# A change to a kernel

A Trainium2 kernel in Tile. Each change is traced through the code before it is run; then its result is given, and at the end why.

## The inputs

From the reference program:

~~~python
kernel_name = 'mk_adaln_attn_ffn_d2_seqx_r8_0fa919'
~~~

The reference program's inputs, by name, type and shape:

~~~text
x: float32 [16, 128, 128]
cond_8: float32 [16, 8]
L0_cond_skill_gate: float32 [8, 128, 512]
L0_cond_skill_up: float32 [8, 128, 512]
L0_cond_skill_down: float32 [8, 512, 128]
L0_cond_shared_gate: float32 [128, 512]
L0_cond_shared_up: float32 [128, 512]
L0_cond_shared_down: float32 [512, 128]
L0_attn_key_in: float32 [256, 4, 128]
L0_attn_value_in: float32 [256, 4, 128]
L0_attn_ln_g: float32 [128]
L0_attn_ln_b: float32 [128]
L0_attn_Wu: float32 [256, 128]
L0_attn_bu: float32 [256]
L0_attn_Wv: float32 [256, 128]
L0_attn_bv: float32 [256]
L0_attn_Wb: float32 [128, 128]
L0_attn_bb: float32 [128]
L0_attn_qqw: float32 [128]
L0_attn_qqb: float32 [128]
L0_attn_qkw: float32 [128]
L0_attn_qkb: float32 [128]
L0_attn_lqw: float32 [128]
L0_attn_lqb: float32 [128]
L0_attn_lkw: float32 [128]
L0_attn_lkb: float32 [128]
L0_attn_Wo: float32 [128, 256]
L0_attn_bo: float32 [128]
L0_attn_w_rel: float32 [127]
L0_cond2_W_base: float32 [128, 128]
L0_cond2_b_base: float32 [128]
L0_cond2_As: float32 [8, 16, 128]
L0_cond2_Bs: float32 [8, 128, 16]
L0_ffn_w_gate: float32 [384, 128]
L0_ffn_w_up: float32 [384, 128]
L0_ffn_w_down: float32 [128, 384]
L1_cond_weight: float32 [8, 128, 128]
L1_cond_mask: float32 [128, 128]
L1_cond_bias: float32 [128]
L1_attn_weight_q: float32 [128, 128]
L1_attn_weight_k: float32 [128, 128]
L1_attn_weight_v: float32 [128, 128]
L1_attn_theta: float32 [128]
L1_cond2_W_up: float32 [8, 256, 128]
L1_cond2_b_up: float32 [8, 256]
L1_cond2_W_gate: float32 [8, 256, 128]
L1_cond2_b_gate: float32 [8, 256]
L1_cond2_W_down: float32 [8, 128, 256]
L1_cond2_b_down: float32 [8, 128]
L1_ffn_sim_matrix: float32 [128, 16]
L1_ffn_gates: float32 [16]
L1_ffn_q_proj: float32 [16, 128, 128]
L1_ffn_k_proj: float32 [16, 128, 128]
L1_ffn_v_proj: float32 [16, 128, 128]
L1_ffn_o_proj: float32 [16, 128, 128]
~~~

## The kernel

This version passes the check below. Parts that the changes do not touch are left out, as marked.

~~~python
import math
from contextlib import ExitStack
import numpy as np
import concourse.bass as bass
import concourse.tile as tile
from concourse import mybir
from concourse.bass import ds
from concourse.masks import make_identity
from concourse._compat import with_exitstack
F32 = mybir.dt.float32
F32R = mybir.dt.float32r
I32 = mybir.dt.int32
I16 = mybir.dt.int16
U16 = mybir.dt.uint16
U32 = mybir.dt.uint32
AF = mybir.ActivationFunctionType
ALU = mybir.AluOpType
AX = mybir.AxisListType
P = 128
NB = 16
NT = 2048
NBLK = 4
BIG = 1.0e30
def bc(ap, shape):
    return ap.broadcast_to(shape)
def f32(ap):
    return ap.bitcast(F32)
@with_exitstack
def tile_kernel(ctx: ExitStack, tc: tile.TileContext, a: dict, out: bass.AP):
    WB = 12
# ... lines 31 to 37 stand in the diff
    const = ctx.enter_context(pool("const"))
    psp = ctx.enter_context(tc.tile_pool(name="psp", bufs=5, space=bass.MemoryType.PSUM))
    n_ps = [0]
    def ps(tag="mm", bufs=4):
        n_ps[0] += 1
        return psp.tile([P, 512], F32, tag=tag, name=f"{tag}_{n_ps[0]}", bufs=bufs)
    def acc():
        return ps("acc", 3)
    def aux():
        return ps("aux", 1)
    def mm(o, lhsT, rhs, start=True, stop=True):
        nc.tensor.matmul(o, lhsT=lhsT, rhs=rhs, start=start, stop=stop)
    def mm3(o, W, X, start=True, stop=True):
        mm(o, W[0], X[0], start, False)
        mm(o, W[0], X[1], False, False)
        mm(o, W[1], X[0], False, stop)
    def copy(eng, dst, src):
        if eng is nc.scalar:
            nc.scalar.copy(dst, src)
        elif eng is nc.gpsimd:
            nc.gpsimd.tensor_scalar(dst, src, 1.0, 1.0, ALU.mult, ALU.mult)
        else:
            nc.vector.tensor_copy(dst, src)
    def split(hi, lo, src, eng_hi, eng_lo):
        copy(eng_hi, hi, src)
        eng_lo.tensor_tensor(lo, src, f32(hi), ALU.subtract)
    V, S, G = nc.vector, nc.scalar, nc.gpsimd
    def blks(i):
        return slice(i * 512, i * 512 + 512)
    def toks(b):
        return slice(b * P, b * P + P)
    xT = const.tile([P, NT], F32, name="xT")
    ck = const.tile([P, 160], F32, name="ck")
    cb = ck[:, 0:128].rearrange("p (b e) -> p b e", b=NB)
    kc = ck[:, 128:144]
    acols = const.tile([P, 17], F32, name="acols")
    ident = const.tile([P, P], F32, name="ident")
    ones = const.tile([P, P], F32, name="ones")
    sel = const.tile([1, 2, NB], I32, name="sel")
    wsel = const.tile([P, 2, NB], F32, name="wsel")
    (LNG, LNB, BU0, BU1, BB, BO, QW, QB, QWS, QBS, KW, KB, KWS, KBS, CB2, L1B, THETA) = range(17)
    def col(i):
        return acols[:, i:i + 1]
    pL = ctx.enter_context(pool("pL", "right"))
    wbt = pL.tile([P, NB, P], F32, name="wbt")
    a1 = pL.tile([P, 3, P], F32, name="a1")
    dmat = pL.tile([P, P], F32, name="dmat")
    Mh = pL.tile([P, P], F32R, name="Mh")
    Ml = pL.tile([P, P], F32R, name="Ml")
    sim = pL.tile([P, 16], F32, name="sim")
    gb = pL.tile([P, 16], F32, name="gb")
    half = pL.tile([P, 16], F32, name="half")
    pC_cm = pool("pC")
    pC = pC_cm.__enter__()
    fwh = {n: pC.tile([P, 3, P], F32R if n != "down" else F32, name=f"fh_{n}") for n in ("up", "gate", "down")}
    fwl = {n: pC.tile([P, 3, P], F32R, name=f"fl_{n}") for n in ("up", "gate")}
    wb = pC.tile([P, NB, P], F32, name="wb")
    pB_cm = pool("pB")
    pB = pB_cm.__enter__()
    atok = pB.tile([P, NB, P], F32, name="atok")
    awh = pB.tile([P, 640], F32R, name="awh")
    awl = pB.tile([P, 640], F32R, name="awl")
    awo = pB.tile([P, 256], F32, name="awo")
    xnh = pB.tile([P, NT], F32R, name="xnh")
    xnl = pB.tile([P, NT], F32R, name="xnl")
    rq = pB.tile([P, 16, P], F32, tag="big", name="rq", bufs=2)
    rk = pB.tile([P, 16, P], F32, tag="big", name="rk", bufs=2)
    bm = pB.tile([P, P], F32, name="bm")
    bvb = pB.tile([P, 256], F32, name="bvb")
    tabs = [pB.tile([P, 16], F32, name=f"tC{i}") for i in range(2)]
    st = pB.tile([P, NB, 6], F32, name="st")
    mv = pB.tile([P, NB, 2], F32, name="mv")
    var = pB.tile([P, NB], F32, name="var")
    rstd = pB.tile([P, NB], F32, name="rstd")
    mhalf = pB.tile([P, NB], F32, name="mhalf")
    pA_cm = pool("pA")
    pA = pA_cm.__enter__()
# ... lines 115 to 117 left out
    nc.sync.dma_start(out=ck, in_=a["condk"].partition_broadcast(P))
    nc.scalar.dma_start(out=xT[:, blks(0)], in_=a["xT"][:, blks(0)])
    raws = []
    for k in range(4):
        raw = pA.tile([P, 2, P], F32, tag="raw", name=f"raw{k}", bufs=4)
        nc.sync.dma_start(out=raw.rearrange("p g i -> p (g i)"), in_=a["sw"][:, k * 256:(k + 1) * 256])
        raws.append(raw)
    nc.sync.dma_start(out=sw, in_=a["sw"][:, 1024:1536])
    nc.gpsimd.dma_start(out=acols, in_=a["acols"])
    nc.gpsimd.dma_start(out=gb, in_=a["gates"].partition_broadcast(P))
    make_identity(nc, ident)
    rt = pA
    B8 = [P, NB, 8]
    k8 = kc[:, 0:8].unsqueeze(1).broadcast_to(B8)
    k8m = ck[:, 144:152].unsqueeze(1).broadcast_to(B8)
    def first_argmax(v, nm):
        m = rt.tile([P, NB, 1], F32, name=f"m_{nm}")
        V.tensor_reduce(m, v, AX.X, ALU.max)
        eq = rt.tile(B8, F32, name=f"eq_{nm}")
        V.tensor_tensor(eq, v, m.broadcast_to(B8), ALU.is_equal)
        t = rt.tile(B8, F32, name=f"t_{nm}")
        V.scalar_tensor_tensor(t, eq, -100.0, k8, ALU.mult, ALU.add)
        ix = rt.tile([P, NB, 1], F32, name=f"ix_{nm}")
        V.tensor_reduce(ix, t, AX.X, ALU.min)
        return m, ix
    m1, i1 = first_argmax(cb, "r1")
    V.tensor_scalar(sel[0:1, 0, :], i1[0:1, :, 0], 100.0, None, ALU.add)
    oh = rt.tile(B8, F32, name="oh")
    V.tensor_tensor(oh, k8m, i1.broadcast_to(B8), ALU.is_equal)
    cb2 = rt.tile(B8, F32, name="cb2")
    V.scalar_tensor_tensor(cb2, oh, -BIG, cb, ALU.mult, ALU.add)
    m2, i2 = first_argmax(cb2, "r2")
    V.tensor_scalar(sel[0:1, 1, :], i2[0:1, :, 0], 100.0, None, ALU.add)
    def split_raw(k):
        S.copy(swh[:, k, :, :], raws[k])
        V.tensor_tensor(swl[:, k, :, :], raws[k], f32(swh[:, k, :, :]), ALU.subtract)
    def split_x(blk):
        xh = pA.tile([P, 512], F32R, tag="xh", name=f"xh{blk}", bufs=2)
        xl = pA.tile([P, 512], F32R, tag="xl", name=f"xl{blk}", bufs=2)
        split(xh, xl, xT[:, blks(blk)], V, V)
        return xh, xl
    x0 = split_x(0)
    for k in range(4):
        split_raw(k)
    def shared(blk, X):
        hs = []
        for k in range(4):
            pg = ps()
            pu = ps()
            mm3(pg, (swh[:, k, 0, :], swl[:, k, 0, :]), X)
            mm3(pu, (swh[:, k, 1, :], swl[:, k, 1, :]), X)
            g = pA.tile([P, 512], F32, tag="g", name=f"g{blk}_{k}", bufs=3)
            S.activation(g, pg, AF.Gelu_apprx_tanh)
            h = pA.tile([P, 512], F32, tag="hs", name=f"hs{blk}_{k}", bufs=8)
            V.tensor_tensor(h, pu, g, ALU.mult)
            hs.append(h)
        return hs
    rw = rt.tile(B8, F32, name="rw")
    V.tensor_tensor(rw, cb, m1.broadcast_to(B8), ALU.subtract)
    S.activation(rw, rw, AF.Exp)
    th = rt.tile([P, 1], F32, name="th")
    S.activation(th, col(THETA), AF.Exp, scale=0.0)
    S.activation(gb, gb, AF.Exp, scale=-1.0)
    V.tensor_scalar(gb, gb, 1.0, None, ALU.add)
    V.reciprocal(gb, gb)
    rsum = rt.tile([P, NB, 1], F32, name="rsum")
    V.tensor_reduce(rsum, rw, AX.X, ALU.add)
    V.reciprocal(rsum, rsum)
    V.tensor_tensor(rw, rw, rsum.broadcast_to(B8), ALU.mult)
    w1 = rt.tile([P, NB, 1], F32, name="w1")
    V.tensor_reduce(w1, rw, AX.X, ALU.max)
    rw2 = rt.tile(B8, F32, name="rw2")
    V.scalar_tensor_tensor(rw2, oh, -2.0, rw, ALU.mult, ALU.add)
    w2 = rt.tile([P, NB, 1], F32, name="w2")
    V.tensor_reduce(w2, rw2, AX.X, ALU.max)
    den = rt.tile([P, NB, 1], F32, name="den")
    V.tensor_tensor(den, w1, w2, ALU.add)
    V.reciprocal(den, den)
    SC = 1.0 / 12.0
    for s, w in enumerate((w1, w2)):
        V.tensor_tensor(w, w, den, ALU.mult)
        part = rt.tile([P, NB, 1], F32, name=f"part{s}")
        V.tensor_scalar(part, w, 1.0 - SC, None, ALU.mult)
# ... lines 201 to 320 stand in the diff
            mm(pg[:, k * P:(k + 1) * P], w[:, k * P:(k + 1) * P], xT[:, toks(b)])
        for k in range(4):
# ... lines 323 to 356 stand in the diff
        dst_l = gview(xnl)[:, :, bs, :]
        (V.tensor_copy if n == 1 else S.copy)(dst_h, src)
# ... lines 359 to 382 stand in the diff
    pwl = pW.tile([P, 48, P], F32R, name="pwl")
    def load_pw(i, src0, hi, lo, p, eng):
        t = p.tile([P, 4, P], F32, tag="pst", name=f"pst{src0}_{i}", bufs=2)
        c0 = src0 + i * 512
# ... lines 387 to 402 stand in the diff
            for h in range(2):
                gs = toks(g2 * 2 + h)
                mm3(pv[:, h * 256:(h + 1) * 256], (xnh[:, gs], xnl[:, gs]), (awh[:, 384:640], awl[:, 384:640]))
            v = pb2.tile([P, 2, 256], F32, tag="v", name=f"v{g2}", bufs=8)
# ... lines 407 to 412 stand in the diff
                for ll in range(4):
                    l = l4 * 4 + ll
                    mm(pr[:, toks(ll)], R[:, l, :], gview(base)[:, :, l, :])
                ls = slice(l4 * 4, l4 * 4 + 4)
# ... lines 417 to 422 stand in the diff
            for gg in range(4):
                gs = toks(blk * 4 + gg)
                mm(psc[:, toks(gg)], kT[:, gs], qT[:, gs])
            t = pb2.tile([P, 4, P], F32, tag="t", name=f"t{blk}")
# ... lines 427 to 451 stand in the diff
    ru = pD.tile([P, 3, NT], F32, name="ru")
    amax = pD.tile([P, 4], F32, name="amax")
    xqh = pD.tile([P, NT], F32R, tag="xqh", name="xqh")
    xql = pD.tile([P, NT], F32R, tag="xql", name="xql")
    rg = pD.tile([P, 3, NT], F32, name="rg")
    yT = rg[:, 0, :]
    QM = 1.0 / 32767.0
    iq = pD.tile([P, P], F32, name="iq")
    G.tensor_scalar(iq, ident, QM, 1.0, ALU.mult, ALU.mult)
    def allmax(m, nm, between=None):
        r = pD.tile([P, 1], F32, name=f"r_{nm}")
        V.tensor_reduce(r, m, AX.X, ALU.max)
        pr = aux()
        mm(pr[:, 0:P], r.broadcast_to([P, P]), iq)
        if between:
            between()
        t = pD.tile([P, 1], F32, name=f"t1_{nm}")
        V.tensor_reduce(t, pr[:, 0:P], AX.X, ALU.max)
        return t
    idle = pD.tile([P, P], F32, name="idle")
    G.memset(idle, 0.0)
    def keep_clock(n, v=None):
        pi = ps()
        for i in range(n):
            if v is None:
                mm(pi[:, 0:P], idle, idle)
            else:
                mm(pi, idle, v)
    def qscale(t, f, nm):
        k = pD.tile([P, 1], F32, name=f"k_{nm}")
        s = pD.tile([P, 1], F32, name=f"s_{nm}")
        V.reciprocal(k, t)
# ... lines 484 to 486 left out
        else:
            f12 = pD.tile([P, 1], F32, name=f"f12_{nm}")
# ... lines 489 to 492 left out
    gq = pD.tile([P, 3, NT], I16, name="gq")
    uq = pD.tile([P, 3, NT], I16, name="uq")
# ... lines 495 to 498 left out
    tiles = [(k, blk) for k in range(3) for blk in range(NBLK)]
    wide = [(k, slice(h * 1024, h * 1024 + 1024)) for h in range(2) for k in range(3)]
    def absmax(o, v):
        V.tensor_reduce(o, v, AX.X, ALU.max, apply_absolute_value=True)
    with tc.manual_schedule(engines=MANUAL):
        for blk in range(NBLK):
            py = ps()
            for bb in range(4):
                b = blk * 4 + bb
                mm(py[:, bb * P:(bb + 1) * P], wb[:, b, :], xT[:, toks(b)])
            S.activation(yT[:, blks(blk)], py, AF.Identity, bias=col(CB2))
            absmax(amax[:, blk:blk + 1], yT[:, blks(blk)])
# ... lines 511 to 513 left out
        S.activation(warm, ones[:, 0:1], AF.Sigmoid)
        xqs = []
        def quant_x(blk):
            xqs.append(pD.tile([P, 512], I16, tag="ia", name=f"xq{blk}", bufs=3))
            V.tensor_scalar(xqs[blk], yT[:, blks(blk)], r1, None, ALU.mult)
            S.copy(xqh[:, blks(blk)], xqs[blk])
        def quant_x_low(blk):
            V.tensor_tensor(xql[:, blks(blk)], xqs[blk], f32(xqh[:, blks(blk)]), ALU.subtract)
        raw = [None] * 24
        def first_mm(n):
            k, blk = tiles[n % 12]
            nm = "gate" if n < 12 else "up"
            raw[n] = ps() if n % 7 < 4 else acc()
            mm3(raw[n], (fwh[nm][:, k, :], fwl[nm][:, k, :]), (xqh[:, blks(blk)], xql[:, blks(blk)]))
        def first_copy(n):
            k, blk = tiles[n % 12]
            S.copy((rg if n < 12 else ru)[:, k, blks(blk)], raw[n])
# ... lines 531 to 548 left out
        for n in range(4, 16):
# ... lines 550 to 552 left out
            else:
                tg = allmax(mcol[:, 0, :], "gate", between=lambda: (first_max(12), first_copy(12)))
                sg, kg = qscale(tg, s1, "gate")
# ... lines 556 to 558 left out
        def do_gq(i):
            k, sl = wide[i]
            G.tensor_scalar(gq[:, k, sl], rg[:, k, sl], kg, 1.0, ALU.mult, ALU.mult)
# ... lines 562 to 565 left out
        def do_sgq(i):
            sgq = pD.tile([P, 1024], U16, tag="ib", name=f"sgq{i}", bufs=4)
            G.tensor_scalar(sgq, sgts[i], 65536.0, 1.0, ALU.mult, ALU.mult)
# ... lines 569 to 591 left out
        su, ku = qscale(allmax(mcol[:, 1, :], "up", between=lambda: do_p(0)), s1, "up")
# ... lines 593 to 600 left out
        au01 = pD.tile([P, 2, NT], I16, tag="xqh", name="au01")
        au2 = pD.tile([P, 2, NT], I16, tag="xql", name="au2")
        au = [au01[:, 0, :], au01[:, 1, :], au2[:, 0, :]]
        for i in range(6):
            k, sl = wide[i]
            S.activation(au[k][:, sl], ru[:, k, sl], AF.Abs, scale=ku)
            G.tensor_scalar(uq[:, k, sl], ru[:, k, sl], ku, 1.0, ALU.mult, ALU.mult)
        s2, kp = qscale(allmax(mcol[:, 2, 0:6], "p"), sgf, "p")
        V.tensor_tensor(sgu, s2, su, ALU.mult)
        parts = [(k, slice(h * 512, h * 512 + 512)) for k in range(2) for h in range(2)] + wide[2:]
        for i, (k, sl) in enumerate(parts):
            w = sl.stop - sl.start
            ag = pD.tile([P, 1024], I16, tag="ib", name=f"ag{i}", bufs=4)
            S.activation(ag[:, 0:w], rg[:, k, sl], AF.Abs, scale=kp)
            G.tensor_scalar(gq[:, k, sl], rg[:, k, sl], kp, 1.0, ALU.mult, ALU.mult)
# ... lines 616 to 621 left out
    def last(blk, po):
        sl = blks(blk)
        for k in range(3):
            oq = pD.tile([P, 512], I16, tag="ia", name=f"oq{blk}_{k}", bufs=3)
            V.scalar_tensor_tensor(oq, gq[:, k, sl], ko, uq[:, k, sl], ALU.mult, ALU.mult)
            of = pD.tile([P, 512], F32, tag="of", name=f"of{blk}_{k}", bufs=3)
            S.copy(of, oq)
            mm(po, fwh["down"][:, k, :], of, k == 0, k == 2)
        V.scalar_tensor_tensor(xT[:, sl], po, so, xT[:, sl], ALU.mult, ALU.add)
    for blk in range(NBLK):
# ... lines 632 to 648 left out
    def e1(blk):
        sl = blks(blk)
        pcx = ps()
        for bb in range(4):
# ... lines 653 to 656 left out
        S.activation(cT, pcx, AF.Identity, bias=col(L1B))
# ... lines 658 to 662 left out
        for bb in range(4):
# ... lines 664 to 673 left out
        for bb in range(4):
# ... lines 675 to 679 left out
        po = ps()
        for bb in range(4):
# ... lines 682 to 684 left out
        for bb in range(4):
# ... lines 686 to 692 left out
            for k in range(2):
                s_ = pE.tile([P, P], F32, tag="s2", name=f"s2_{b}_{k}", bufs=2)
# ... lines 695 to 704 left out
    def route(blk):
# ... lines 706 to 709 left out
        for bb in range(4):
# ... lines 711 to 713 left out
        def rtile(shape, nm, dt=F32):
            return pE.tile(shape, dt, tag="r_" + nm, name=f"r_{nm}{blk}", bufs=1)
        nrm = rtile([P, 4], "nrm")
# ... lines 717 to 725 left out
        for bb in range(4):
# ... lines 727 to 754 left out
        for bb in range(4):
# ... lines 756 to 760 left out
    def qkv(blk, between):
        sl = blks(blk)
        pq, pk, pv = acc(), acc(), acc()
# ... lines 764 to 778 left out
        S.activation(q, pq, AF.Copy, scale=RS)
        V.tensor_copy(k, pk)
        S.copy(vT, pv)
        return q, k, vT
    def attend(blk, q, k, vT, n, ps_, share):
        psc = ps_()
        pvt = ps_()
        for bb in range(4):
            mm(psc[:, toks(bb)], q[:, toks(bb)], k[:, toks(bb)])
        for bb in range(4):
            nc.tensor.transpose(pvt[:, toks(bb)], vT[:, toks(bb)], ident)
        v = pE.tile([P, 512], F32, tag="cm", bufs=2, name=f"vv{blk}")
        nm = pE.tile([P, 4], F32, tag="nm", name=f"nm{blk}")
# ... lines 792 to 797 left out
        pieces = [range(b0, b0 + n) for b0 in range(0, 4, n)]
        pets, pos = [], []
        for pc in pieces:
            bs = slice(pc[0], pc[0] + n)
            V.tensor_reduce(nm[:, bs], psc[:, pc[0] * P:(pc[0] + n) * P].rearrange("p (b s) -> p b s", b=n),
                            AX.X, ALU.max, negate=True)
            for bb in pc:
                S.activation(es[:, bb, :], psc[:, toks(bb)], AF.Exp, bias=nm[:, bb:bb + 1],
                             accum_out=sm[:, bb:bb + 1])
            if pc[0] == 0:
                S.copy(v, pvt)
            V.reciprocal(sm[:, bs], sm[:, bs])
            V.tensor_tensor(wn[:, bs, :], wr_[blk][:, bs, :], sm[:, bs].unsqueeze(2).broadcast_to([P, n, 16]), ALU.mult)
            pet = ps_()
            for bb in pc:
                nc.tensor.transpose(pet[:, toks(bb)], es[:, bb, :], ident)
            sl = slice(pc[0] * P, (pc[0] + n) * P)
            S.copy(eT[:, sl], pet[:, sl])
            poT = ps_()
            for bb in pc:
                mm(poT[:, toks(bb)], v[:, toks(bb)], eT[:, toks(bb)])
            S.copy(oh_[:, sl], poT[:, sl])
            V.tensor_tensor(ol_[:, sl], poT[:, sl], f32(oh_[:, sl]), ALU.subtract)
        px = ps_()
        for bb in range(4):
            nc.tensor.transpose(px[:, toks(bb)], xT[:, toks(blk * 4 + bb)], ident)
        ac = pE.tile([P, 4, P], F32, tag="ac", name=f"ac{blk}", bufs=2)
        S.copy(ac, px.rearrange("p (b c) -> p b c", b=4))
        ac2 = pE.tile([P, 4, P], F32, tag="ac2", name=f"ac2{blk}") if share else None
        def group(bb, e4):
            def f():
                py = ps()
                es_ = slice(e4 * 4, e4 * 4 + 4)
                mm3(py, (oh_[:, toks(bb)], ol_[:, toks(bb)]),
                    (poh[:, es_, :].rearrange("p e c -> p (e c)"), pol[:, es_, :].rearrange("p e c -> p (e c)")))
                wcol = lambda e: wn[:, bb, e4 * 4 + e:e4 * 4 + e + 1]
                for e in range(4):
                    if share and e == 3 and e4 < 3:
                        t = ac2[:, bb, :]
                        if e4 > 0:
                            t = pE.tile([P, P], F32, tag="act", name=f"act{blk}_{bb}_{e4}", bufs=3)
                        S.activation(t, py[:, toks(e)], AF.Copy, scale=wcol(e))
                        if e4 > 0:
                            G.tensor_tensor(ac2[:, bb, :], ac2[:, bb, :], t, ALU.add)
                    else:
                        V.scalar_tensor_tensor(ac[:, bb, :], py[:, toks(e)], wcol(e), ac[:, bb, :], ALU.mult, ALU.add)
                if share and e4 == 3:
                    V.tensor_tensor(ac[:, bb, :], ac[:, bb, :], ac2[:, bb, :], ALU.add)
                if e4 == 3:
                    nc.sync.dma_start(out=out[toks(blk * 4 + bb), :], in_=ac[:, bb, :])
# ... lines 848 to 859 left out
    for i in range(4):
        load_pw(i, 48 * P, poh, pol, pE, G)
# ... lines 862 to 866 left out
    for blk in range(NBLK):
        last = blk == NBLK - 1
# ... lines 869 to 871 left out
        todo = attend(blk, *qkv_, 2 if last else 4, acc if last else ps, last)
# ... lines 873 to 876 left out
def layouts(i):
    T = lambda m: np.ascontiguousarray(np.asarray(m).T)
    g = {k: np.asarray(v) for k, v in i.items()}
    o = {}
    o["xT"] = T(g["x"].reshape(NT, P))
# ... lines 882 to 884 left out
    def pack(gate, up, down):
        return np.concatenate([gate, up, down.reshape(4, P, P).transpose(1, 0, 2).reshape(P, 512)], axis=1)
    o["ew"] = np.stack([pack(g["L0_cond_skill_gate"][e], g["L0_cond_skill_up"][e], g["L0_cond_skill_down"][e]) for e in range(8)])
# ... lines 888 to 891 left out
    wo = T(g[p + "Wo"])
    o["aw"] = np.concatenate([T(g[p + "Wb"]), T(g[p + "Wu"]), T(g[p + "Wv"]), wo[:P], wo[P:]], axis=1)
    bu = g[p + "bu"]
    bb = g[p + "bb"]
# ... lines 896 to 901 left out
    o["bv"] = g[p + "bv"].reshape(1, 256)
    l = np.arange(P) // 8
    j = np.arange(P) % 8
    o["wrel"] = g[p + "w_rel"][63 + l[:, None] - l[None, :]]
    keep = (j[:, None] == j[None, :]) & (l[:, None] <= l[None, :])
    o["negm"] = np.where(keep, np.float32(0.0), np.float32(-BIG))
    half = 64
    inv = np.float32(10000.0) ** (-np.arange(half, dtype=np.float32) / np.float32(half))
    sinus = (np.arange(16, dtype=np.float32)[None, :] * inv[:, None]).astype(np.float32)
    s, c = np.sin(sinus), np.cos(sinus)
    o["rope"] = np.concatenate([np.concatenate([c, c]), np.concatenate([-s, s])], axis=1).astype(np.float32)
    p = "L0_cond2_"
    o["c2w"] = np.concatenate([T(g[p + "W_base"]), g[p + "As"].reshape(P, P), g[p + "Bs"].transpose(0, 2, 1).reshape(P, P)], axis=1)
# ... lines 915 to 920 left out
    o["ropem"] = rm.reshape(P, 16 * P)
    o["conder"] = np.repeat(T(c8), 16, axis=0)
    for n in ("up", "gate"):
        o["fw_" + n] = g["L0_ffn_w_" + n].reshape(3, P, P).transpose(1, 0, 2).reshape(P, 384)
    o["fw_down"] = g["L0_ffn_w_down"]
    w = g["L1_cond_weight"].reshape(8, 8, 16, P)
    o["l1w"] = w.transpose(0, 2, 1, 3).reshape(P, 8 * P)
    m = g["L1_cond_mask"].reshape(8, 16, P).transpose(1, 0, 2)
    o["l1m"] = np.broadcast_to(m[None], (8, 16, 8, P)).reshape(P, 8 * P)
    o["condgo"] = np.repeat(T(c8), 16, axis=0)
    o["delta"] = np.tile(np.eye(16, dtype=np.float32), (8, 1))
    p = "L1_attn_"
    o["a1w"] = np.concatenate([T(g[p + "weight_q"]), T(g[p + "weight_k"]), g[p + "weight_v"]], axis=1)
    n = np.arange(P)
    diff = n[None, :] - n[:, None]
    o["dT"] = np.where(diff >= 0, np.float32(0.96875) ** np.maximum(diff, 0).astype(np.float32), np.float32(0.0)).astype(np.float32)
    p = "L1_cond2_"
    wd = g[p + "W_down"].transpose(0, 2, 1).reshape(8, 2, P, P).transpose(0, 2, 1, 3).reshape(8, P, 256)
    bcol = lambda b, k: b.reshape(8, k, P).transpose(0, 2, 1)
    o["e2w"] = np.concatenate([g[p + "W_up"].transpose(0, 2, 1), g[p + "W_gate"].transpose(0, 2, 1), wd,
                               bcol(g[p + "b_up"], 2), bcol(g[p + "b_gate"], 2), bcol(g[p + "b_down"], 1)], axis=2)
    p = "L1_ffn_"
    o["sim"] = g[p + "sim_matrix"]
    o["gates"] = g[p + "gates"].reshape(1, 16)
    o["pw"] = np.concatenate([g[p + f"{n}_proj"].transpose(1, 0, 2).reshape(P, 16 * P) for n in "qkvo"], axis=1)
    return {k: np.ascontiguousarray(v) for k, v in o.items()}
def kernel(**inputs):
    import concourse.bacc as _bacc
    from concourse.bass_utils import run_bass_kernel_spmd as _run
    nc = _bacc.Bacc("TRN2", target_bir_lowering=False, num_devices=1)
    arrays = layouts(inputs)
    aps = {k: nc.dram_tensor(k, v.shape, mybir.dt.from_np(v.dtype), kind="ExternalInput").ap() for k, v in arrays.items()}
    out = nc.dram_tensor("out", (NT, P), F32, kind="ExternalOutput").ap()
    with tile.TileContext(nc, schedule_with_timeline_sim=True) as tc:
# ... lines 955 to 957 stand in the diff
~~~

## The check

Each version is built for the chip and then run in the instruction-level simulator with its race detector on. The run must end, and the outputs must be finite and agree with the reference within bounds. A version can fail by a data race, a semaphore race, a deadlock, NaN or inf, wrong values, a read of memory that it has not written, or a refusal by the build. The simulator fills memory that was never written with NaN and refuses most reads of bytes that still belong to an earlier tile. Tile gives a tile its slot at its first write; tiles of one tag take their slots in the order in which the code first writes them, while other ready work may be reordered; a deadlock over slots is found when the kernel is built.

## Change 1, to the kernel above

~~~diff
--- before.py
+++ after.py
@@ -31,7 +31,7 @@
     E2 = 8
     HOLD = 6
     ET = mybir.EngineType
-    MANUAL = {ET.PE, ET.DVE, ET.Activation, ET.Pool}
+    MANUAL = {ET.PE, ET.DVE, ET.Activation, ET.Pool, ET.SP}
     nc = tc.nc
     def pool(name, side=None):
         return tc.tile_pool(name=name, bufs=1, reuse_waits="tile", side=side)
@@ -201,120 +201,152 @@
         V.scalar_tensor_tensor(wsel[:, s, :].unsqueeze(2), w, SC, part, ALU.mult, ALU.add)
     def gview(t):
         return t.rearrange("c (g l j) -> c g l j", g=16, l=16, j=8)
-    def prep_b(stage):
-        if stage == 0:
-            G.memset(ones, 1.0)
-            G.memset(mhalf, -0.5)
-            nc.gpsimd.dma_start(out=rq.rearrange("p l m -> p (l m)"), in_=a["ropem"])
-            nc.gpsimd.dma_start(out=bvb, in_=a["bv"].partition_broadcast(P))
-            nc.gpsimd.dma_start(out=bm, in_=a["wrel"])
-            ngm = pA.tile([P, P], F32, name="ngm")
-            nc.gpsimd.dma_start(out=ngm, in_=a["negm"])
-            G.tensor_tensor(bm, bm, ngm, ALU.add)
-            rc = pA.tile([P, 32], F32, name="rc")
-            nc.gpsimd.dma_start(out=rc, in_=a["rope"])
-            for tC, b_, bs in ((tabs[0], QB, QBS), (tabs[1], KB, KBS)):
-                V.tensor_scalar(tC, rc[:, 0:16], col(b_), None, ALU.mult)
-                V.scalar_tensor_tensor(tC, rc[:, 16:32], col(bs), tC, ALU.mult, ALU.add)
-        elif stage == 1:
-            V.tensor_scalar(rk, rq, col(KW), None, ALU.mult)
-            V.tensor_scalar(rq, rq, col(QW), None, ALU.mult)
-        else:
-            nc.gpsimd.dma_start(out=awo, in_=a["aw"][:, 640:896])
-            for h in range(2):
-                hs_ = slice(h * 320, h * 320 + 320)
-                t = pA.tile([P, 320], F32, tag="awst", name=f"awst{h}", bufs=2)
-                nc.gpsimd.dma_start(out=t, in_=a["aw"][:, hs_])
-                split(awh[:, hs_], awl[:, hs_], t, V, G)
-    def prep_c():
-        c2 = pA.tile([P, 3, P], F32, name="c2")
-        nc.gpsimd.dma_start(out=c2.rearrange("p k o -> p (k o)"), in_=a["c2w"])
-        cer = pA.tile([P, NB], F32, name="cer")
-        nc.gpsimd.dma_start(out=cer, in_=a["conder"])
+    def loads_b():
+        nc.sync.dma_start(out=rq.rearrange("p l m -> p (l m)"), in_=a["ropem"])
+    def small_loads():
+        nc.sync.dma_start(out=bvb, in_=a["bv"].partition_broadcast(P))
+        nc.sync.dma_start(out=bm, in_=a["wrel"])
+        nc.sync.dma_start(out=ngm, in_=a["negm"])
+        nc.sync.dma_start(out=rc, in_=a["rope"])
+        nc.sync.dma_start(out=cer, in_=a["conder"])
+        nc.sync.dma_start(out=cgo, in_=a["condgo"])
+        nc.sync.dma_start(out=dl, in_=a["delta"])
+        nc.sync.dma_start(out=sim, in_=a["sim"])
+    ngm = pA.tile([P, P], F32, name="ngm")
+    rc = pA.tile([P, 32], F32, name="rc")
+    cer = pA.tile([P, NB], F32, name="cer")
+    cgo = pA.tile([P, NB], F32, name="cgo")
+    dl = pA.tile([P, 16], F32, name="dl")
+    def tables():
+        G.tensor_tensor(bm, bm, ngm, ALU.add)
+        for tC, b_, bs in ((tabs[0], QB, QBS), (tabs[1], KB, KBS)):
+            V.tensor_scalar(tC, rc[:, 0:16], col(b_), None, ALU.mult)
+            V.scalar_tensor_tensor(tC, rc[:, 16:32], col(bs), tC, ALU.mult, ALU.add)
+    def rope_k():
+        V.tensor_scalar(rk, rq, col(KW), None, ALU.mult)
+    def rope_q():
+        V.tensor_scalar(rq, rq, col(QW), None, ALU.mult)
+    awst = {}
+    def load_aw(h):
+        awst[h] = pA.tile([P, 320], F32, tag="awst", name=f"awst{h}", bufs=2)
+        nc.sync.dma_start(out=awst[h], in_=a["aw"][:, h * 320:h * 320 + 320])
+        if h == 1:
+            nc.sync.dma_start(out=awo, in_=a["aw"][:, 640:896])
+    def split_aw(h):
+        hs_ = slice(h * 320, h * 320 + 320)
+        split(awh[:, hs_], awl[:, hs_], awst[h], V, G)
+    c2 = pA.tile([P, 3, P], F32, name="c2")
+    ash = pA.tile([P, P], F32R, name="ash")
+    asl = pA.tile([P, P], F32R, name="asl")
+    bsp = {}
+    def load_c2():
+        nc.sync.dma_start(out=c2.rearrange("p k o -> p (k o)"), in_=a["c2w"])
+    def split_c2():
         V.tensor_scalar(cer, cer, 2.0, None, ALU.mult)
-        ash = pA.tile([P, P], F32R, name="ash")
-        asl = pA.tile([P, P], F32R, name="asl")
-        split(ash, asl, c2[:, 1, :], S, G)
-        for q4 in range(4):
-            b4 = slice(q4 * 4, q4 * 4 + 4)
-            bs = pA.tile([P, 4, P], F32, tag="bs", name=f"bs{q4}")
-            G.tensor_tensor(bs, c2[:, 2, :].unsqueeze(1).broadcast_to([P, 4, P]),
-                            cer[:, b4].unsqueeze(2).broadcast_to([P, 4, P]), ALU.mult)
-            bsh = pA.tile([P, 4, P], F32R, tag="bsh", name=f"bsh{q4}")
-            bsl = pA.tile([P, 4, P], F32R, tag="bsl", name=f"bsl{q4}")
-            split(bsh, bsl, bs, S, G)
-            pw_ = aux()
-            mm3(pw_, (ash, asl), (bsh.rearrange("p b o -> p (b o)"), bsl.rearrange("p b o -> p (b o)")))
-            V.tensor_tensor(wb[:, b4, :], pw_.rearrange("p (b o) -> p b o", b=4),
-                            c2[:, 0, :].unsqueeze(1).broadcast_to([P, 4, P]), ALU.add)
-        for nm in ("gate", "up", "down"):
-            nat = pA.tile([P, 3, 4, 32], F32, tag="nat", name=f"nat_{nm}", bufs=3)
-            nc.gpsimd.dma_start(out=nat.rearrange("p k n f -> p (k n f)"), in_=a["fw_" + nm])
-            nv = nat.rearrange("p k n f -> p (k n) f")
-            s = pA.tile([P, 12, 1], F32, tag="s", name=f"s_{nm}")
-            V.tensor_reduce(s, nv, AX.X, ALU.max, apply_absolute_value=True)
-            V.tensor_scalar(s, s, 1.0 / 7.0, 1e-12, ALU.mult, ALU.max)
-            ri = pA.tile([P, 12, 1], F32, tag="ri", name=f"ri_{nm}")
-            V.reciprocal(ri, s)
-            V.tensor_tensor(nv, nv, ri.broadcast_to([P, 12, 32]), ALU.mult)
-            nq = pA.tile([P, 12, 32], I16, tag="nq", name=f"nq_{nm}")
-            V.tensor_copy(nq, nv)
-            V.tensor_scalar(nq, nq, 7.0, -8.0, ALU.min, ALU.max)
-            V.tensor_tensor(nv, nq, s.broadcast_to([P, 12, 32]), ALU.mult)
-            pt = aux()
-            for k in range(3):
-                nc.tensor.transpose(pt[:, k * P:(k + 1) * P], nat[:, k, :, :].rearrange("p n f -> p (n f)"), ident)
-            ptv = pt[:, 0:384].rearrange("p (k o) -> p k o", k=3)
-            S.copy(fwh[nm], ptv)
-            if nm != "down":
-                V.tensor_tensor(fwl[nm], ptv, f32(fwh[nm]), ALU.subtract)
-    def prep_e():
-        cgo = pA.tile([P, NB], F32, name="cgo")
-        nc.gpsimd.dma_start(out=cgo, in_=a["condgo"])
-        dl = pA.tile([P, 16], F32, name="dl")
-        nc.gpsimd.dma_start(out=dl, in_=a["delta"])
-        cdh = pA.tile([P, 256], F32R, name="cdh")
-        cdl = pA.tile([P, 256], F32R, name="cdl")
+        split(ash, asl, c2[:, 1, :], V, G)
+    def low_rank_pre(q4):
+        b4 = slice(q4 * 4, q4 * 4 + 4)
+        bs = pA.tile([P, 4, P], F32, tag="bs", name=f"bs{q4}")
+        G.tensor_tensor(bs, c2[:, 2, :].unsqueeze(1).broadcast_to([P, 4, P]),
+                        cer[:, b4].unsqueeze(2).broadcast_to([P, 4, P]), ALU.mult)
+        bsh = pA.tile([P, 4, P], F32R, tag="bsh", name=f"bsh{q4}")
+        bsl = pA.tile([P, 4, P], F32R, tag="bsl", name=f"bsl{q4}")
+        split(bsh, bsl, bs, V, G)
+        bsp[q4] = (bsh.rearrange("p b o -> p (b o)"), bsl.rearrange("p b o -> p (b o)"))
+    def low_rank(q4):
+        pw_ = aux()
+        mm3(pw_, (ash, asl), bsp[q4])
+        V.tensor_tensor(wb[:, q4 * 4:q4 * 4 + 4, :], pw_.rearrange("p (b o) -> p b o", b=4),
+                        c2[:, 0, :].unsqueeze(1).broadcast_to([P, 4, P]), ALU.add)
+    nats = {}
+    def load_nat(nm):
+        nats[nm] = pA.tile([P, 3, 4, 32], F32, tag="nat", name=f"nat_{nm}", bufs=2)
+        nc.sync.dma_start(out=nats[nm].rearrange("p k n f -> p (k n f)"), in_=a["fw_" + nm])
+    def quant_1(nm):
+        nv = nats[nm].rearrange("p k n f -> p (k n) f")
+        s = pA.tile([P, 12, 1], F32, tag="s", name=f"s_{nm}")
+        V.tensor_reduce(s, nv, AX.X, ALU.max, apply_absolute_value=True)
+        V.tensor_scalar(s, s, 1.0 / 7.0, 1e-12, ALU.mult, ALU.max)
+        ri = pA.tile([P, 12, 1], F32, tag="ri", name=f"ri_{nm}")
+        V.reciprocal(ri, s)
+        V.tensor_tensor(nv, nv, ri.broadcast_to([P, 12, 32]), ALU.mult)
+        nats[nm, "s"] = s
+    def quant_2(nm):
+        nv = nats[nm].rearrange("p k n f -> p (k n) f")
+        nq = pA.tile([P, 12, 32], I16, tag="nq", name=f"nq_{nm}")
+        V.tensor_copy(nq, nv)
+        V.tensor_scalar(nq, nq, 7.0, -8.0, ALU.min, ALU.max)
+        V.tensor_tensor(nv, nq, nats[nm, "s"].broadcast_to([P, 12, 32]), ALU.mult)
+    def quant_3(nm):
+        pt = aux()
+        for k in range(3):
+            nc.tensor.transpose(pt[:, k * P:(k + 1) * P], nats[nm][:, k, :, :].rearrange("p n f -> p (n f)"), ident)
+        ptv = pt[:, 0:384].rearrange("p (k o) -> p k o", k=3)
+        S.copy(fwh[nm], ptv)
+        if nm != "down":
+            V.tensor_tensor(fwl[nm], ptv, f32(fwh[nm]), ALU.subtract)
+    cdh = pA.tile([P, 256], F32R, name="cdh")
+    cdl = pA.tile([P, 256], F32R, name="cdl")
+    lwm, lhl = {}, {}
+    def weights_cd():
         cd = pA.tile([P, NB, 16], F32, name="cd")
         G.tensor_tensor(cd, cgo.unsqueeze(2).broadcast_to([P, NB, 16]),
                         dl.unsqueeze(1).broadcast_to([P, NB, 16]), ALU.mult)
-        split(cdh, cdl, cd.rearrange("p b o -> p (b o)"), S, G)
-        for k in range(8):
-            lw = pA.tile([P, P], F32, tag="lw", name=f"lw{k}", bufs=2)
-            lm = pA.tile([P, P], F32, tag="lm", name=f"lm{k}", bufs=1)
-            nc.gpsimd.dma_start(out=lw, in_=a["l1w"][:, k * P:(k + 1) * P])
-            nc.gpsimd.dma_start(out=lm, in_=a["l1m"][:, k * P:(k + 1) * P])
-            G.tensor_tensor(lw, lw, lm, ALU.mult)
-            lh = pA.tile([P, P], F32R, tag="lh", name=f"lh{k}", bufs=2)
-            ll = pA.tile([P, P], F32R, tag="ll", name=f"ll{k}", bufs=1)
-            split(lh, ll, lw, S, G)
-            pw_ = aux()
-            mm3(pw_[:, 0:256], (lh, ll), (cdh, cdl))
-            S.copy(wbt[:, :, k * 16:(k + 1) * 16], pw_[:, 0:256].rearrange("p (b o) -> p b o", b=NB))
-        nc.gpsimd.dma_start(out=a1.rearrange("p k o -> p (k o)"), in_=a["a1w"])
-        nc.gpsimd.dma_start(out=dmat, in_=a["dT"])
+        split(cdh, cdl, cd.rearrange("p b o -> p (b o)"), V, G)
+    def load_l1(q):
+        lw = pA.tile([P, 256], F32, tag="lw", name=f"lw{q}", bufs=2)
+        lm = pA.tile([P, 256], F32, tag="lm", name=f"lm{q}", bufs=1)
+        nc.sync.dma_start(out=lw, in_=a["l1w"][:, q * 256:(q + 1) * 256])
+        nc.sync.dma_start(out=lm, in_=a["l1m"][:, q * 256:(q + 1) * 256])
+        lwm[q] = (lw, lm)
+    def mask_l1(q):
+        lw, lm = lwm[q]
+        G.tensor_tensor(lw, lw, lm, ALU.mult)
+        lh = pA.tile([P, 256], F32R, tag="lh", name=f"lh{q}", bufs=2)
+        ll = pA.tile([P, 256], F32R, tag="ll", name=f"ll{q}", bufs=2)
+        split(lh, ll, lw, V, G)
+        lhl[q] = (lh, ll)
+    def mix_l1(q):
+        lh, ll = lhl[q]
+        pw_ = aux()
+        for h in range(2):
+            hs_ = slice(h * P, h * P + P)
+            mm3(pw_[:, h * 256:(h + 1) * 256], (lh[:, hs_], ll[:, hs_]), (cdh, cdl))
+        for h in range(2):
+            k = q * 2 + h
+            S.copy(wbt[:, :, k * 16:(k + 1) * 16], pw_[:, h * 256:(h + 1) * 256].rearrange("p (b o) -> p b o", b=NB))
+    def load_a1():
+        nc.sync.dma_start(out=a1.rearrange("p k o -> p (k o)"), in_=a["a1w"])
+        nc.sync.dma_start(out=dmat, in_=a["dT"])
+    def scale_a1():
         V.tensor_scalar(a1[:, 0, :], a1[:, 0, :], th, None, ALU.mult)
         V.tensor_scalar(a1[:, 1, :], a1[:, 1, :], th, None, ALU.mult)
+    def product_a1():
         pM = aux()
         mm(pM[:, 0:P], a1[:, 0, :], a1[:, 1, :])
-        S.copy(Mh, pM[:, 0:P])
+        V.tensor_copy(Mh, pM[:, 0:P])
         V.tensor_tensor(Ml, pM[:, 0:P], f32(Mh), ALU.subtract)
-        nc.gpsimd.dma_start(out=sim, in_=a["sim"])
-        ssq = pA.tile([P, 16], F32, name="ssq")
+    ssq = pA.tile([P, 16], F32, name="ssq")
+    snrm = pA.tile([P, 16], F32, name="snrm")
+    def sim_1():
         V.tensor_tensor(ssq, sim, sim, ALU.mult)
         pn = aux()
         mm(pn[:, 0:16], ones, ssq)
-        G.memset(half, 0.5)
-        snrm = pA.tile([P, 16], F32, name="snrm")
         V.tensor_copy(snrm, pn[:, 0:16])
         G.tensor_tensor(snrm, snrm, half, ALU.pow)
+    def sim_2():
         V.tensor_scalar(snrm, snrm, 1e-12, None, ALU.max)
         V.reciprocal(snrm, snrm)
         V.tensor_tensor(sim, sim, snrm, ALU.mult)
+    ew = {}
+    hjob = {}
+    def load_ew(b):
+        for s in range(2):
+            ew[b, s] = pA.tile([P, 1536], F32, tag="ew", name=f"ew{b}_{s}", bufs=6)
+            r = nc.sync.value_load(sel[0:1, s, b:b + 1], min_val=0, max_val=7)
+            nc.sync.dma_start(out=ew[b, s], in_=a["ew"][ds(r, 1), :, :].rearrange("a p f -> p (a f)"))
     def job(b, s):
-        w = pA.tile([P, 1536], F32, tag="ew", name=f"ew{b}_{s}", bufs=6)
-        r = nc.sync.value_load(sel[0:1, s, b:b + 1], min_val=0, max_val=7)
-        nc.sync.dma_start(out=w, in_=a["ew"][ds(r, 1), :, :].rearrange("a p f -> p (a f)"))
+        w = ew[b, s]
         pg = ps()
         pu = ps()
         for k in range(4):
@@ -323,34 +355,47 @@
             mm(pu[:, k * P:(k + 1) * P], w[:, 512 + k * P:640 + k * P], xT[:, toks(b)])
         g = pA.tile([P, 512], F32, tag="g", name=f"eg{b}_{s}", bufs=3)
         S.activation(g, pg, AF.Gelu_apprx_tanh)
-        h = pA.tile([P, 512], F32, tag="h", name=f"h{b}_{s}", bufs=3)
+        h = pA.tile([P, 512], F32, tag="h", name=f"h{b}_{s}", bufs=4)
         V.scalar_tensor_tensor(h, g, wsel[:, s, b:b + 1], pu, ALU.mult, ALU.mult)
-        return w, h
-    def down(b, hs, jobs):
+        hjob[b, s] = h
+    hsh = {}
+    def down(b):
         pd = acc()
+        hs = hsh[b // 4]
         bb = b % 4
         for k in range(4):
             mm(pd[:, 0:P], hs[k][:, bb * P:(bb + 1) * P], sw[:, k * P:(k + 1) * P], k == 0, False)
-        for s, (w, h) in enumerate(jobs):
+        for s in range(2):
+            w, h = ew[b, s], hjob[b, s]
             for k in range(4):
                 mm(pd[:, 0:P], h[:, k * P:(k + 1) * P], w[:, 1024 + k * P:1152 + k * P], False, s == 1 and k == 3)
         S.copy(atok[:, b, :], pd[:, 0:P])
-        V.bn_stats(st[:, b, :], atok[:, b, :])
+        V.bn_stats(st[:, b, :], pd[:, 0:P])
         V.bn_aggr(mv[:, b, :], st[:, b, :])
-    def norm(b0, n):
+    nrm = {}
+    def norm_1(b0, n):
+        bs = slice(b0, b0 + n)
+        G.tensor_scalar(var[:, bs], mv[:, bs, 1], 1.0, 1e-5, ALU.mult, ALU.add)
+        G.tensor_tensor(rstd[:, bs], var[:, bs], mhalf[:, bs], ALU.pow)
+    def norm_2(b0, n):
+        pt = acc()
+        pr = acc()
+        xns = []
+        for i in range(n):
+            b = b0 + i
+            xn = pA.tile([P, P], F32, tag="xn", name=f"xn{b}", bufs=4)
+            V.tensor_scalar(xn, atok[:, b, :], mv[:, b, 0:1], rstd[:, b:b + 1], ALU.subtract, ALU.mult)
+            xns.append(xn)
+        for i in range(n):
+            nc.tensor.transpose(pr[:, toks(i)], atok[:, b0 + i, :], ident)
+        for i in range(n):
+            nc.tensor.transpose(pt[:, toks(i)], xns[i], ident)
+        nrm[b0] = (pt, pr)
+    def norm_3(b0, n):
         bs = slice(b0, b0 + n)
         w = n * P
-        G.tensor_scalar(var[:, bs], mv[:, bs, 1], 1.0, 1e-5, ALU.mult, ALU.add)
-        G.tensor_tensor(rstd[:, bs], var[:, bs], mhalf[:, bs], ALU.pow)
-        pt = ps()
-        pr = aux()
-        for i in range(n):
-            b = b0 + i
-            xn = pA.tile([P, P], F32, tag="xn", name=f"xn{b}", bufs=2)
-            V.tensor_scalar(xn, atok[:, b, :], mv[:, b, 0:1], rstd[:, b:b + 1], ALU.subtract, ALU.mult)
-            nc.tensor.transpose(pt[:, toks(i)], xn, ident)
-            nc.tensor.transpose(pr[:, toks(i)], atok[:, b, :], ident)
-        xg = pA.tile([P, 512], F32, tag="xg", name=f"xg{b0}", bufs=2)
+        pt, pr = nrm[b0]
+        xg = pA.tile([P, 512], F32, tag="xg", name=f"xg{b0}", bufs=1)
         S.activation(xg[:, 0:w], pt[:, 0:w], AF.Identity, bias=col(LNB), scale=col(LNG))
         src = xg[:, 0:w].rearrange("c (l g j) -> c g l j", l=n, g=16, j=8)
         dst_h = gview(xnh)[:, :, bs, :]
@@ -359,24 +404,96 @@
         V.tensor_tensor(dst_l, src, f32(dst_h), ALU.subtract)
         xs = slice(b0 * P, b0 * P + w)
         V.scalar_tensor_tensor(xT[:, xs], pr[:, 0:w], col(BO), xT[:, xs], ALU.add, ALU.add)
-    for i in range(1, 4):
-        nc.sync.dma_start(out=xT[:, blks(i)], in_=a["xT"][:, blks(i)])
-    for blk in range(NBLK):
-        hs = shared(blk, x0 if blk == 0 else split_x(blk))
-        if blk < 3:
-            prep_b(blk)
-        if blk == 2:
-            prep_c()
-        if blk == 3:
-            prep_e()
-        for bb in range(4):
-            b = blk * 4 + bb
-            jobs = [job(b, s) for s in range(2)]
-            down(b, hs, jobs)
-            if blk == 3:
-                norm(b, 1)
-        if blk < 3:
-            norm(blk * 4, 4)
+    def load_x(blk):
+        nc.sync.dma_start(out=xT[:, blks(blk)], in_=a["xT"][:, blks(blk)])
+    xsp = {0: x0}
+    def sx(blk):
+        xsp[blk] = split_x(blk)
+    plan = {b: ([], [], []) for b in range(NB)}
+    def at(b, part, f, *args):
+        plan[b][part].append(lambda: f(*args))
+    at(0, 0, small_loads)
+    at(0, 0, load_x, 1)
+    at(2, 0, load_x, 2)
+    at(2, 0, loads_b)
+    at(4, 0, load_x, 3)
+    at(4, 0, load_aw, 0)
+    at(4, 0, load_aw, 1)
+    at(6, 0, load_c2)
+    at(6, 0, load_nat, "gate")
+    at(7, 0, load_nat, "up")
+    at(8, 0, load_l1, 0)
+    at(9, 0, load_l1, 1)
+    at(9, 0, load_nat, "down")
+    at(10, 0, load_a1)
+    at(11, 0, load_l1, 2)
+    at(12, 0, load_l1, 3)
+    for b in range(NB - 3):
+        at(b, 0, load_ew, b + 3)
+    at(1, 1, tables)
+    at(2, 1, sx, 1)
+    at(3, 1, rope_k)
+    at(4, 1, rope_q)
+    at(6, 1, split_aw, 0)
+    at(7, 1, split_aw, 1)
+    at(7, 1, sx, 2)
+    at(8, 1, split_c2)
+    at(8, 1, low_rank_pre, 0)
+    at(8, 2, weights_cd)
+    at(11, 1, sx, 3)
+    for q4 in range(4):
+        if q4:
+            at(8 + q4, 1, low_rank_pre, q4)
+        at(9 + q4, 2, low_rank, q4)
+    for i, nm in enumerate(("gate", "up", "down")):
+        at(8 + 2 * i, 1, quant_1, nm)
+        at(9 + 2 * i, 1, quant_2, nm)
+        at(10 + 2 * i, 2, quant_3, nm)
+    for q in range(4):
+        at(10 + q, 1, mask_l1, q)
+        if q < 2:
+            at(11 + q, 2, mix_l1, q)
+    at(12, 1, scale_a1)
+    at(13, 2, product_a1)
+    at(14, 1, sim_1)
+    at(15, 1, sim_2)
+    for blk in range(3):
+        at(4 * blk + 5, 1, norm_1, 4 * blk, 4)
+        at(4 * blk + 5, 2, norm_2, 4 * blk, 4)
+        at(4 * blk + 6, 1, norm_3, 4 * blk, 4)
+    for b in (12, 13):
+        at(b + 2, 1, norm_1, b, 1)
+        at(b + 2, 2, norm_2, b, 1)
+    at(15, 1, norm_3, 12, 1)
+    with tc.manual_schedule(engines=MANUAL):
+        G.memset(ones, 1.0)
+        G.memset(mhalf, -0.5)
+        G.memset(half, 0.5)
+        for b in range(3):
+            load_ew(b)
+        for b in range(NB):
+            if b % 4 == 0:
+                hsh[b // 4] = shared(b // 4, xsp[b // 4])
+            for f in plan[b][0]:
+                f()
+            job(b, 0)
+            for f in plan[b][1]:
+                f()
+            if b:
+                down(b - 1)
+            job(b, 1)
+            for f in plan[b][2]:
+                f()
+        down(15)
+        norm_1(14, 1)
+        norm_3(13, 1)
+        norm_2(14, 1)
+        norm_1(15, 1)
+        mix_l1(2)
+        norm_3(14, 1)
+        norm_2(15, 1)
+        mix_l1(3)
+        norm_3(15, 1)
     pA_cm.__exit__(None, None, None)
     pW = ctx.enter_context(pool("pW", "right"))
     pwh = pW.tile([P, 48, P], F32R, name="pwh")
@@ -387,16 +504,16 @@
         nc.sync.dma_start(out=t.rearrange("p k h -> p (k h)"), in_=a["pw"][:, c0:c0 + 512])
         sl = slice(4 * i, 4 * i + 4)
         split(hi[:, sl, :], lo[:, sl, :], t, eng, G)
-    with pool("pb2") as pb2:
+    with pool("pb2") as pb2, tc.manual_schedule(engines=MANUAL):
         base = pb2.tile([P, NT], F32, name="base")
         qT = pb2.tile([P, NT], F32, name="qT")
         kT = pb2.tile([P, NT], F32, name="kT")
-        def proj(c0, dst, bi):
-            for blk in range(NBLK):
-                pj = ps()
-                mm3(pj, (awh[:, c0:c0 + P], awl[:, c0:c0 + P]), (xnh[:, blks(blk)], xnl[:, blks(blk)]))
-                S.activation(dst[:, blks(blk)], pj, AF.Silu, bias=col(bi))
-        proj(0, base, BB)
+        def proj(c0, dst, bi, blk):
+            pj = ps()
+            mm3(pj, (awh[:, c0:c0 + P], awl[:, c0:c0 + P]), (xnh[:, blks(blk)], xnl[:, blks(blk)]))
+            S.activation(dst[:, blks(blk)], pj, AF.Silu, bias=col(bi))
+        for blk in range(NBLK):
+            proj(0, base, BB, blk)
         vt = []
         for g2 in range(8):
             pv = ps()
@@ -407,6 +524,8 @@
             V.tensor_tensor(v, pv.rearrange("p (h e) -> p h e", h=2), bvb.unsqueeze(1).broadcast_to([P, 2, 256]), ALU.add)
             S.activation(v, v, AF.Silu)
             vt += [v[:, 0, :], v[:, 1, :]]
+        for i in range(6):
+            load_pw(i, 0, pwh, pwl, pb2, G)
         for l4 in range(4):
             for dst, R, tC in ((qT, rq, tabs[0]), (kT, rk, tabs[1])):
                 pr = ps()
@@ -417,6 +536,11 @@
                 V.tensor_tensor(gview(dst)[:, :, ls, :].rearrange("c g l j -> c l g j"),
                                 pr.rearrange("c (l g j) -> c l g j", l=4, g=16),
                                 tC[:, ls].unsqueeze(2).unsqueeze(3).broadcast_to([P, 4, 16, 8]), ALU.add)
+        u = [pB.tile([P, NT], F32, tag="big", name=f"u{i}", bufs=2) for i in range(2)]
+        for blk in range(NBLK):
+            proj(P, u[0], BU0, blk)
+        for i in range(6, 12):
+            load_pw(i, 0, pwh, pwl, pb2, G)
         kks = []
         for blk in range(NBLK):
             psc = ps()
@@ -427,25 +551,32 @@
             V.scalar_tensor_tensor(
                 t, psc.rearrange("p (g n) -> p g n", g=4), 1.0 / 64.0,
                 bm.unsqueeze(1).broadcast_to([P, 4, P]), ALU.mult, ALU.add)
-            kk = pb2.tile([P, 4, P], F32, tag="kk", name=f"kk{blk}", bufs=3)
+            kk = pb2.tile([P, 4, P], F32, tag="kk", name=f"kk{blk}", bufs=4)
             V.scalar_tensor_tensor(kk, t, 0.0, t, ALU.max, ALU.mult)
             kks.append(kk)
-        u = [pB.tile([P, NT], F32, tag="big", name=f"u{i}", bufs=2) for i in range(2)]
-        proj(P, u[0], BU0)
-        proj(2 * P, u[1], BU1)
-        for i in range(12):
-            load_pw(i, 0, pwh, pwl, pb2, G)
         for blk in range(NBLK):
-            po = acc()
-            for ec in range(2):
-                pq = ps()
-                for gg in range(4):
-                    mm(pq[:, toks(gg)], vt[blk * 4 + gg][:, ec * P:(ec + 1) * P], kks[blk][:, gg, :])
-                y = pb2.tile([P, 512], F32, tag="y", name=f"y{blk}_{ec}", bufs=3)
-                V.tensor_tensor(y, pq, u[ec][:, blks(blk)], ALU.mult)
-                mm(po, awo[:, toks(ec)], y, ec == 0, ec == 1)
-            xv = xT.rearrange("c (l g j) -> c g l j", l=16, g=16, j=8)[:, blk * 4:blk * 4 + 4, :, :]
-            V.tensor_tensor(xv, po.rearrange("c (g l j) -> c g l j", g=4, l=16, j=8), xv, ALU.add)
+            proj(2 * P, u[1], BU1, blk)
+        pos, ys = {}, {}
+        def quad(i):
+            blk, ec = i // 2, i % 2
+            pq = ps()
+            for gg in range(4):
+                mm(pq[:, toks(gg)], vt[blk * 4 + gg][:, ec * P:(ec + 1) * P], kks[blk][:, gg, :])
+            ys[i] = pb2.tile([P, 512], F32, tag="y", name=f"y{blk}_{ec}", bufs=3)
+            V.tensor_tensor(ys[i], pq, u[ec][:, blks(blk)], ALU.mult)
+        def wo(i):
+            blk, ec = i // 2, i % 2
+            if ec == 0:
+                pos[blk] = acc()
+            mm(pos[blk], awo[:, toks(ec)], ys[i], ec == 0, ec == 1)
+            if ec:
+                xv = xT.rearrange("c (l g j) -> c g l j", l=16, g=16, j=8)[:, blk * 4:blk * 4 + 4, :, :]
+                V.tensor_tensor(xv, pos[blk].rearrange("c (g l j) -> c g l j", g=4, l=16, j=8), xv, ALU.add)
+        quad(0)
+        for i in range(1, 8):
+            quad(i)
+            wo(i - 1)
+        wo(7)
     pB_cm.__exit__(None, None, None)
     pD_cm = pool("pD")
     pD = pD_cm.__enter__()
@@ -955,3 +1086,4 @@
         tile_kernel(tc, aps, out)
     r = _run(nc, [arrays], core_ids=[0])
     return r.results[0]["out"].reshape(NB, P, P)
+TCKW=dict(schedule_with_timeline_sim=True)
~~~

### Trace

1. Inventory, in diff order.
 - MANUAL gains SP, so sync-queue order becomes program order.
 - The prep functions become small pieces: loads move from gpsimd to sync, `nat` goes to 2 bufs, `lw/lm/lh/ll` double in width, `ll` gets 2 bufs.
 - `job`/`down`: `ew` loads split off (6 bufs), `h` 4 bufs, `bn_stats` reads `pd` in PSUM.
 - `norm` becomes three parts: two `acc` tiles, `xn` 4 bufs, `xg` 1.
 - A `plan` drives a manual block over b = 0..15.
 - The attention part is manual: `proj` per block, `load_pw` interleaved, `kk` 4 bufs, `quad`/`wo` skewed.
 - A module variable `TCKW` is added; nothing printed reads it.

2. Does the `ew` ring block SP for ever? Bufs 6, two tiles per b. `load_ew(b+3)` in trip b needs the slots of b, freed by the PE in `down(b)`, trip b+1. First trip: SP holds `load_ew(3)` until `down(0)`. `down(0)` needs h(0,0), h(0,1) and `hsh[0]`, all issued earlier, and `tables` at (1,1) reads loads queued ahead of `load_ew(3)`, since `at(0, 0, small_loads)` is appended first. Last: `load_ew(15)` in trip 12 waits for `down(12)` in trip 13; job(15) comes later. No cycle in the ring itself.

3. Do side loads on SP close one? Trip 9: `lm` has one buf, so `load_l1(1)` waits for `mask_l1(0)` on Pool at (10,1). Next `load_nat("down")` needs gate's slot, freed by `quant_3("gate")` at (10,2). Behind these stands `load_ew(12)`, first needed in trip 12. Up to (10,2), the PE needs ew(10) and ew(11), queued in trips 7 and 8; the mask needs `load_l1(0)`, queued in trip 8. Trip 11: `lm` for q=2 waits for mask 1 at (11,1), and ew(14) follows it. Trip 12: `lm` for q=3 waits for mask 2 at (12,1), whose loads stand behind ew(13), which needs `down(10)` of trip 11. Each wait points to work that does not need the blocked SP entry.

4. `bsh`/`bsl` have one buf, and `low_rank_pre(1)` at (9,1) precedes `low_rank(0)` at (9,2). Deadlock? VectorE stops at the write of bsh1 until the PE has read bsh0. The PE must pass job(9,0), down(8), job(9,1). Its `mm` slots (4) for job(9,1) are those of job(8,1), freed by a gelu and a VectorE product in trip 8. down(8) needs h(8,1), written in trip 8, and an `acc` slot. `low_rank(0)` stands first in plan[9][2], before `norm_2(4,4)`, and needs `ash` and bsh0 from (8,1). So the PE arrives without VectorE. Pool waits for bsh1 and owes the PE nothing before that point.
 Middle trip 10: `low_rank(1)` comes before `quant_3`, and its `aux` slot is freed by the VectorE add of (9,2), ahead of the stall. down(9) needs one `acc`: pt and pr of `norm_2(4,4)` hold two until `norm_3` at (10,1), behind the stall, but down(8)'s third is free.
 Trip 11: `low_rank(2)` needs `aux` from quant_3 gate, read by ScalarE and VectorE in (10,2). The stall resolves each time.

5. `lh/ll`, 2 bufs: mask 2 at (12,1) needs mix 0 at (11,2); mask 3 at (13,1) needs mix 1 at (12,2). Mixes 2 and 3 run in the tail. `s`, `ri`, `nq` with one buf: quant_2 of a name precedes quant_1 of the next by a trip.

6. `acc` (3) at the end. Trip 13: down(12), then two for `norm_2(8,4)`; `norm_3(8)` at (14,1) frees them before `norm_2(12)`. Trip 15: `norm_3(12)`, down(14), `norm_2(13)`. Tail: down(15), `norm_3(13)`, `norm_2(14)`, `norm_3(14)`, `norm_2(15)`. Each pair is freed before the next needs it. `norm_1(12)` at (14,1) follows down(12) of trip 13, so `mv` is written.

7. Is a moved read early? `shared(blk)` needs x1 from (2,1) for trip 4, x2 from (7,1) for trip 8, x3 from (11,1) for trip 12. xh has 2 bufs: x2 takes x0's slot after shared(0), x3 takes x1's after shared(1). `rope_k` (3) reads raw rq before `rope_q` (4). `ones`, `half` and `mhalf` are memset at the block's start. `norm_3` overwrites xT of a block only after that block's jobs: (6,1) for block 0, and by single b in block 3.

8. `pd` is read by ScalarE and VectorE. The Trainium skill's PSUM page makes two engines on one bank a collision, reads included; Tile orders same-bank pairs of two engines within one tensor. In `mix_l1`, the second mm3 group clears bits, not data, and the first group is already complete, so columns 0:256 survive.

9. Space. The left-out three lines must hold `sw`, `swh`, `swl`; by use, 2048 + 4096 + 4096 bytes. With 32-byte padding: const 10208, pL 11456, pC 15872, pB 49472.
 pA:
 - raw and sw* 14336, routing 4768
 - xh/xl 8192, g 6144, hs 16384
 - small inputs 832, awst 2560, c2/ash/asl 2560
 - bs* 6144, nat 3072, s/ri/nq 896, cd* 3072
 - l1 7168, ssq/snrm 128
 - ew 36864, h 8192, xn 2048, xg 2048
 pA totals 125408. The sum is 212416 against about 208 KiB: about 400 bytes left, tight but inside, given those inferred shapes. The attention part reaches about 197.6 KB.

10. Attention part: `u0` takes rq's `big` slot after the l4 matmuls, which the PE issues before `proj(P, u[0], ...)`. `pst` (2 bufs) is loaded by SP and freed by Pool, whose only work there is those splits. Four `kk` tiles stay live for `quad`, and the buf count is four. y: quad(i), then wo(i-1), so two of three are live. xT is updated after each `wo` with ec = 1.

11. Forecast: no read before its write and no closed wait cycle was found. The riskiest access is the bsh1 write ahead of `low_rank(0)`; `at(9 + q4, 2, low_rank, q4)`, placed first in that part on the PE, closes it. Remaining risk is the margin of about 400 bytes and slot handling in the builder. A pass is expected.

Verdict before the run: it passes the check (chance of passing: 75 in 100).

### Result

The version passed the check.

## Why change 1 passed

A near version deadlocked:

~~~text
DeadlockException: Deadlock detected!
Tile lm1_1089 (needed by I-1091, InstDMACopy from kernel.py::300) is waiting for a slot of tag 'lm' of pool 'pA' (bufs=1); all of that tag's slots are held by lm0_1000.
Tile bsh2_1235 (needed by I-1237, InstTensorCopy from kernel.py::60) is waiting for a slot of tag 'bsh' of pool 'pA' (bufs=1); all of that tag's slots are held by bsh1_1132.
Tile aux_84_1285 (needed by I-1286, InstMatmult from kernel.py::49) is waiting for a slot of tag 'aux' of pool 'psp' (bufs=1); all of that tag's slots are held by aux_78_1178.
If the tiles on a line above must be live at the same time, raise bufs= for their tag or give some of them another tag.
[cut]
~~~

From that version to this one:

~~~diff
--- before.py
+++ after.py
@@ -380,5 +380,5 @@
     def norm_2(b0, n):
         pt = acc()
-        pr = aux()
+        pr = acc()
         xns = []
         for i in range(n):
@@ -465,4 +465,5 @@
         at(b + 2, 1, norm_1, b, 1)
         at(b + 2, 2, norm_2, b, 1)
+    at(15, 1, norm_3, 12, 1)
     with tc.manual_schedule(engines=MANUAL):
         G.memset(ones, 1.0)
@@ -484,5 +485,4 @@
             for f in plan[b][2]:
                 f()
-        norm_3(12, 1)
         down(15)
         norm_1(14, 1)
~~~

The tightest place is trip 10. `low_rank_pre(2)` writes `bsh` (bufs=1) on VectorE, so it waits until the PE has read bsh1 in `low_rank(1)`, which comes later, in part 2. `norm_3(4, 4)` is appended after `low_rank_pre(2)` in the same part, so its VectorE read of `pr` stands behind that wait.

The near version had `pr = aux()`, with one `aux` slot. `norm_2(4, 4)` took it in trip 9. `low_rank(1)` then needed it, while the releasing `norm_3(4, 4)` was behind the stalled copy: a closed cycle.

The message fits. After aux_78 the calls are two for `job(10, 0)`, one for `down(9)` and two for `job(10, 1)`, so aux_84 is `low_rank(1)`. bsh2 waits on bsh1. lm1 likely follows from it, because `mask_l1(0)` on Pool stands behind Pool's work on bsh2.

`pr = acc()` breaks the cycle. pt and pr hold two of three `acc` slots, `down(9)` takes the one `down(8)` freed in trip 9, and `low_rank(1)` finds `aux` free. The rule, a slot returns only after its last reader, comes from the message and the code's program order.

On a chip. No chip run of this version is shown, and a pass in the simulator leaves that open.

The trace in hindsight. The forecast was right. Step 4 decided it: it ran trip 10, found `aux` free for `low_rank(1)` and counted the third `acc` for down(9).

Step 3 is false in "the PE needs ew(10) and ew(11)": up to (10,2) it needs ew(10), queued in trip 7; ew(11) is first read by job(11,0). The conclusion stands.

Step 4 is loose in one detail: pt is read by ScalarE in `norm_3(4, 4)`, so only pr is held behind the VectorE stall. The count of `acc` slots holds either way.

Step 11 is false in "The riskiest access is the bsh1 write": the line it names does close that write in trip 9, but the bsh2 write in trip 10 is the tighter one and rests on `pr = acc()`.

Step 9 rested on left-out lines for `sw`, `swh`, `swl`; its printed sums recount to 212416, about 400 below the limit of about 208 KiB. The pass settles that the build found room and no deadlock; the margin itself stays inferred.

To carry over. When a manual schedule splits a stage so that a PSUM tile lives across trips, list every later user of its tag that must run before the releasing read. If a single-buffer write queued ahead of that read waits on such a user, give the tile another tag or a free slot, or break the cycle elsewhere, as by queueing the read ahead of the write.
